# A change to a kernel

A Trainium2 kernel in raw Bass. Each change is traced through the code before it is run; then its result is given, and at the end why.

## The inputs

From the reference program:

~~~python
kernel_name = 'mk_conv_attn_hybrid_d4_conv_nchw512_r2_e3ce12'
~~~

The reference program's inputs, by name, type and shape:

~~~text
x: float32 [4, 256, 32, 32]
L0_conv_g_w: float32 [1, 256]
L0_conv_g_b: float32 [1]
L0_conv_theta_w: float32 [1, 256]
L0_conv_theta_b: float32 [1]
L0_conv_phi_w: float32 [1, 256]
L0_conv_phi_b: float32 [1]
L0_conv_w_w: float32 [256, 1]
L0_conv_w_b: float32 [256]
L0_conv_bn_gamma: float32 [256]
L0_conv_bn_beta: float32 [256]
L0_conv_bn_mean: float32 [256]
L0_conv_bn_var: float32 [256]
L0_conv_fc1_w: float32 [32, 256]
L0_conv_fc2_w: float32 [256, 32]
L1_conv_Wq: float32 [256, 256]
L1_conv_Wkv: float32 [512, 256]
L1_conv_Wo: float32 [256, 256]
L1_conv_bo: float32 [256]
L2_attn_ip_w: float32 [256, 256]
L2_attn_ip_b: float32 [256]
L2_attn_fw_ln_g: float32 [2, 256]
L2_attn_fw_ln_b: float32 [2, 256]
L2_attn_fw_slow_w: float32 [2, 776, 256]
L2_attn_fw_out_w: float32 [2, 256, 256]
L2_attn_ff_ln_g: float32 [256]
L2_attn_ff_ln_b: float32 [256]
L2_attn_ff_w1: float32 [1024, 256]
L2_attn_ff_b1: float32 [1024]
L2_attn_ff_w2: float32 [256, 1024]
L2_attn_ff_b2: float32 [256]
L2_ffn_input_patterns: float32 [1024, 256]
L2_ffn_process_input_weights: float32 [512, 1024]
L2_ffn_process_values: float32 [512, 128]
L2_ffn_output_input_weights: float32 [1024, 128]
L2_ffn_output_patterns: float32 [1024, 256]
L3_attn_w_qkv: float32 [256, 768]
L3_attn_conv_w: float32 [8, 8]
L3_attn_conv_b: float32 [8]
L3_attn_bn_gamma: float32 [8]
L3_attn_bn_beta: float32 [8]
L3_attn_w_out: float32 [256, 256]
L3_attn_b_out: float32 [256]
L3_ffn_w1: float32 [8, 256, 512]
L3_ffn_b1: float32 [8, 512]
L3_ffn_w2: float32 [8, 512, 256]
L3_ffn_b2: float32 [8, 256]
L3_ffn_wg: float32 [256, 8]
L3_ffn_bg: float32 [8]
~~~

## The kernel

This version passes the check below. Parts that the changes do not touch are left out, as marked.

~~~python
from contextlib import ExitStack
import concourse.bass as bass
from concourse import mybir
ALU = mybir.AluOpType
ACT = mybir.ActivationFunctionType
AX = mybir.AxisListType
F32 = mybir.dt.float32
P = 128
B, C, HW = 4, 256, 1024
T = B * HW
CH = C // P
GROUP = 512
NG = T // GROUP
TILE = 128
NT = T // TILE
HEADS, DH = 8, 32
EPS = 1e-5
VEC = {n: i for i, n in enumerate([
# ... lines 19 to 24 left out
        self.eng, self.sem, self.n = eng, sem, 0
# ... lines 26 to 42 left out
class Core:
    def __init__(self, nc, ctx, d):
        self.nc, self.ctx, self.d, self.sems = nc, ctx, d, []
        self.X = self.sb("X", [P, CH, T])
# ... lines 47 to 50 left out
        self.psum = ctx.enter_context(nc.psum_tensor("psum", [P, 8, 512], F32))
        self.bank = [self.psum[:, i, :] for i in range(8)]
    def sb(self, name, shape, ctx=None):
        return (ctx or self.ctx).enter_context(self.nc.sbuf_tensor(name, shape, F32))
    def sem(self, name):
        self.sems.append(self.nc.alloc_semaphore(name=name))
        return self.sems[-1]
    @staticmethod
    def credit(eng, sem, n):
        eng.sem_inc(sem, n)
# ... lines 61 to 64 left out
    def const(self, name, lo=0, hi=P):
        return self.K[lo:hi, CONST[name], :]
    def load_table(self, act, func):
        act.activation(self.warm[:, self.warmed:self.warmed + 1], self.K[:, 0, 0:1], func)
        self.warmed += 1
    def vec(self, name, half):
        return self.V[:, VEC[name], half:half + 1]
# ... lines 72 to 77 left out
        def _(sp):
            sp.dma_start(k.K[:, :, :], d["const"]).then_inc(s, 16)
            sp.dma_start(k.V[:, :, :], d["vec"]).then_inc(s, 16)
            for h in range(CH):
                sp.dma_start(k.X[:, h, :].rearrange("p (b n) -> p b n", b=B),
                             d["x"][:, P * h:P * h + P, :].rearrange("b p n -> p b n")).then_inc(s, 16)
            sp.wait_ge(s, 16 * (2 + CH))
@stage
def conv_stage(k):
    nc, d, X = k.nc, k.d, k.X
    W = 14
    R = 32
    with ExitStack() as ctx:
        sb = lambda n, s: k.sb(n, s, ctx)
# ... lines 92 to 98 left out
        TH = sb("c_TH", [P, 2, HW])
# ... lines 100 to 119 left out
        s_w, s_map, s_th, s_pool, s_fc1, s_hid, s_fc2, s_exp, s_gst, s_gavg, s_gvar, s_gsd, s_pg, s_joint = (
            k.sem("s_c_" + n) for n in "w map th pool fc1 hid fc2 exp gst gavg gvar gsd pg joint".split())
        s_var, s_std, s_vps, s_vm, s_ops, s_om, s_dch = (
            k.sem("s_c_" + n) for n in "var std vps vm ops om dch".split())
        bank = k.bank
        with nc.Block() as block:
            @block.sync
            def _(sp):
                sp.dma_start(rep[:, :, :, :], d["rep"]).then_inc(s_w, 16)
                sp.dma_start(rep_b[:, :], d["rep_b"]).then_inc(s_w, 16)
                sp.dma_start(fc1[:, :, :], d["fc1"]).then_inc(s_w, 16)
                sp.dma_start(fc2[:, :], d["fc2"]).then_inc(s_w, 16)
                sp.dma_start(wv[:, :, :], d["wv"]).then_inc(s_w, 16)
                sp.dma_start(wo[:, :, :], d["wo"]).then_inc(s_w, 16)
            @block.tensor
            def _(pe):
# ... lines 136 to 159 left out
                def average(b):
                    pe.wait_ge(s_gst, b + 1)
                    at = 16 + 2 * CH * b
# ... lines 163 to 187 left out
            def _(act):
# ... lines 189 to 191 left out
                def take(b):
                    act.wait_ge(s_map, b + 1)
                    if b >= 2:
                        act.wait_ge(s_pool, b - 1)
                    for n in range(2):
                        act.activation(G[:, b % 2, 512 * n:512 * n + 512], bank[3 * n + 2][:, :], ACT.Identity,
                                       bias=rep_b[:, 2:3])
                        last = act.activation(TH[:, b % 2, 512 * n:512 * n + 512], bank[3 * n][:, :], ACT.Identity,
                                              bias=rep_b[:, 0:1])
                    last.then_inc(s_th, 1)
# ... lines 202 to 226 left out
            def _(dve):
                own = Steps(dve, s_dch)
                vec = lambda n: k.V[:, VEC[n], :]
# ... lines 230 to 274 left out
                def group(b):
                    at = 16 + 2 * CH * b
# ... lines 277 to 280 left out
                    dve.tensor_scalar(gv[:, b, 1, :], gv[:, b, 0, :], EPS, None, ALU.add).then_inc(s_gvar, 1)
# ... lines 282 to 314 left out
                for b in range(B):
                    for h in range(CH):
                        xs = X[:, h, b * HW:(b + 1) * HW].rearrange("p (r w) -> p r w", r=32)
                        o = om[:, h, b, :].rearrange("p (r w) -> p r w", r=W).unsqueeze(3).broadcast_to([P, W, W, 2])
                        for r in range(2):
                            v = xs[:, 2 + r:30:2, 2:30].rearrange("p r (w c) -> p r w c", c=2)
                            last = dve.tensor_tensor(v, v, o, ALU.add)
                last.then_inc(s_dch, 1)
                dve.wait_ge(s_dch, own.n + 1)
@stage
def norm_stage(k, name, src, dst, gain=None, shift=None):
    nc = k.nc
    SET = NG // 2
    with ExitStack() as ctx:
        sq = k.sb(f"{name}_sq", [P, SET, CH, GROUP], ctx)
        std = k.sb(f"{name}_std", [P, 2, GROUP], ctx)
        rstd = k.sb(f"{name}_rstd", [P, 2, GROUP], ctx)
        eps = k.sb(f"{name}_eps", [P, 1], ctx)
        s_eps, s_mean, s_cen, s_sq, s_msq, s_std, s_rstd, s_bc, s_out, s_shift = (
            k.sem(f"s_{name}_{n}") for n in "eps mean cen sq msq std rstd bc out shift".split())
        bank = k.bank
        at = lambda ap, g: ap[:, :, GROUP * g:GROUP * g + GROUP]
        both = lambda ap: ap.unsqueeze(1).broadcast_to([P, CH, GROUP])
        quarter = lambda j: slice(32 * j, 32 * j + 32)
        wide = lambda g: bank[4 + g % SET]
        with nc.Block() as block:
            @block.gpsimd
            def _(pool):
                pool.memset(eps[:, :], EPS).then_inc(s_eps, 1)
            @block.tensor
            def _(pe):
                def mean(g):
                    if g >= 2:
                        pe.wait_ge(s_cen, g - 1)
# ... lines 349 to 352 left out
                def squares(b):
                    pe.wait_ge(s_sq, SET * b + SET)
                    for h in range(CH):
                        for j in range(SET):
                            mm = pe.matmul(bank[2 + b][quarter(j), :], k.const("ones")[:, 0:32], sq[:, j, h, :],
                                           start=(h == 0), stop=(h == CH - 1))
                    mm.then_inc(s_msq, 1)
                def spread(b):
                    pe.wait_ge(s_rstd, b + 1)
                    for j in range(SET):
                        if b:
                            pe.wait_ge(s_out, j + 1)
                        pe.matmul(wide(j), k.const("ident")[quarter(j), 32 * j:32 * j + 1].broadcast_to([32, P]),
                                  rstd[quarter(j), b, :], start=True, stop=True).then_inc(s_bc, 1)
                for g in range(SET + 1):
                    mean(g)
                pe.wait_ge(s_eps, 1)
# ... lines 370 to 376 left out
            def _(act):
                k.load_table(act, ACT.Sqrt)
                act.wait_ge(s_eps, 1)
                def square(g):
                    act.wait_ge(s_cen, g + 1)
                    act.activation(sq[:, g % SET, :, :], at(dst, g), ACT.Square).then_inc(s_sq, 1)
                def root(b):
                    act.wait_ge(s_msq, b + 1)
                    act.activation(std[:, b, :], bank[2 + b], ACT.Sqrt, bias=eps[:, :]).then_inc(s_std, 1)
                def move(g):
                    if shift is not None:
                        act.wait_ge(s_out, g + 1)
                        for h in range(CH):
                            to = at(dst, g)[:, h, :]
                            act.activation(to, to, ACT.Identity, bias=k.vec(shift, h)).then_inc(s_shift, 1)
                for b in range(2):
                    for g in range(SET * b, SET * b + SET):
                        square(g)
                    root(b)
                for g in range(NG):
                    move(g)
                if shift is not None:
                    act.wait_ge(s_shift, NG * CH)
            @block.vector
            def _(dve):
                def centre(g):
                    dve.wait_ge(s_mean, g + 1)
                    dve.tensor_tensor(at(dst, g), at(src, g), both(bank[g % 2]), ALU.subtract).then_inc(s_cen, 1)
                def invert(b):
                    dve.wait_ge(s_std, b + 1)
                    dve.reciprocal(rstd[:, b, :], std[:, b, :]).then_inc(s_rstd, 1)
                def scale(g):
                    dve.wait_ge(s_bc, g + 1)
                    dve.wait_ge(s_cen, g + 1)
                    if gain is None:
                        dve.tensor_tensor(at(dst, g), at(dst, g), both(wide(g)), ALU.mult).then_inc(s_out, 1)
                    else:
                        for h in range(CH):
                            to = at(dst, g)[:, h, :]
                            last = dve.scalar_tensor_tensor(to, to, k.vec(gain, h), wide(g), ALU.mult, ALU.mult)
                        last.then_inc(s_out, 1)
                for g in range(SET + 1):
                    centre(g)
                invert(0)
                for g in range(SET + 1, NG):
                    centre(g)
                for g in range(SET):
                    scale(g)
                invert(1)
                for g in range(SET, NG):
# ... lines 427 to 470 stand in the diff
    FF = 1024
    FT = FF // P
    with ExitStack() as ctx:
        w1 = k.sb("ff_w1", [P, CH, FF], ctx)
# ... lines 475 to 481 stand in the diff
            def _(sp):
                sp.dma_start(w1[:, :, :], d["ff_w1"]).then_inc(s_w, 16)
                sp.dma_start(w2[:, :, :], d["ff_w2"]).then_inc(s_w, 16)
                sp.dma_start(b1[:, :], d["ff_b1"]).then_inc(s_w, 16)
            @block.tensor
            def _(pe):
                pe.wait_ge(s_w, 48)
                with pe.Fori(0, NG // 2) as i:
                    for u in range(2):
                        for f in range(FT):
                            if f >= 4:
                                pe.wait_ge(s_relu, i * 2 * FT + u * FT + f - 3)
                            for h in range(CH):
                                mm = pe.matmul(bank[f % 4][:, :], w1[:, h, P * f:P * f + P],
                                               H[:, h, bass.ds(i * 2 * GROUP + u * GROUP, GROUP)],
                                               start=(h == 0), stop=(h == CH - 1))
                            mm.then_inc(s_up, 1)
                        pe.wait_ge(s_relu, i * 2 * FT + (u + 1) * FT)
                        pe.wait_ge(s_out, i * 4 + 2 * u + 2)
                        for o in range(CH):
                            for f in range(FT):
                                mm = pe.matmul(bank[4 + 2 * u + o][:, :], w2[:, f, P * o:P * o + P],
                                               hid[:, u, f, :], start=(f == 0), stop=(f == FT - 1))
                            mm.then_inc(s_down, 1)
            @block.scalar
            def _(act):
                act.wait_ge(s_w, 48)
                with act.Fori(0, NG // 2) as i:
                    for u in range(2):
                        for f in range(FT):
                            act.wait_ge(s_up, i * 2 * FT + u * FT + f + 1)
                            act.activation(hid[:, u, f, :], bank[f % 4][:, :], ACT.Relu,
                                           bias=b1[:, f:f + 1]).then_inc(s_relu, 1)
            @block.vector
            def _(dve):
                k.credit(dve, s_out, 4)
                with dve.Fori(0, NG // 2) as i:
                    for u in range(2):
                        for o in range(CH):
                            dve.wait_ge(s_down, i * 4 + 2 * u + o + 1)
# ... lines 522 to 528 stand in the diff
    n_ = f"fw{layer}"
    QKN = 2 * C
    LEN = TILE // B
    with ExitStack() as ctx:
        sb = lambda n, s: k.sb(f"{n_}_{n}", s, ctx)
        w = sb("w", [P, CH, 3 * C + HEADS])
        stage = sb("stage", [P, CH, TILE])
        mx = sb("mx", [P, 16]); sm = sb("sm", [P, 16]); rs = sb("rs", [P, 16])
        dif = sb("dif", [P, QKN]); ex = sb("ex", [P, QKN])
        q = sb("q", [P, C]); kk = sb("kk", [P, C])
        eb = sb("eb", [P, 3, HEADS])
        rhs = sb("rhs", [P, 2, C]); held = sb("held", [P, 2, C])
        tr = sb("tr", [P, 3, 2, TILE])
        compact = lambda n: sb(n, [P, HEADS, DH])
        l8, l8t, bg, loff, z1, z2, tt, z3, l2 = (compact(n) for n in "l8 l8t bg loff z1 z2 tt z3 l2".split())
# ... lines 544 to 552 left out
        names = ("w staged pj0 pj1 dif exp qk tr trc ga gb bg l8 qm lo t l2 tt z nt y r0 ap rk pu pt ptc "
                 "o ra u ui m fin hold okk oq om late zero in zx go dch").split()
        (s_w, s_staged, s_pj0, s_pj1, s_dif, s_exp, s_qk, s_tr, s_trc, s_ga, s_gb, s_bg, s_l8, s_qm, s_lo,
         s_t, s_l2, s_tt, s_z, s_nt, s_y, s_r0, s_ap, s_rk, s_pu, s_pt, s_ptc,
         s_o, s_ra, s_u, s_ui, s_m, s_fin, s_hold, s_okk, s_oq, s_om, s_late, s_zero, s_in, s_zx, s_go, s_dch) = (k.sem(f"s_{n_}_{n}") for n in names)
        bank, psum = k.bank, k.psum
        rows = lambda c: slice(32 * c, 32 * c + 32)
        flat = lambda ap: ap.rearrange("p h j -> p (h j)")
        pair = lambda c: slice(32 * (c % 2), 32 * (c % 2) + 32)
        place = lambda g, j: 4 * (j % 2) + 2 * g + j // 2
        tokens = lambda i: H[:, :, :].rearrange("p h (b n) -> p h b n", b=B)[:, :, :, bass.ds(i * LEN, LEN)]
        def bodies(body, eng, start=None):
            for i in range(3):
                body(i, True, i >= 1, i >= 2, False)
            with eng.Fori(3, NT) as i:
# ... lines 568 to 576 left out
        with nc.Block() as block:
            @block.sync
            def _(sp):
                sp.dma_start(w[:, :, :], d[f"slow{layer}"]).then_inc(s_w, 16)
# ... lines 581 to 601 left out
            def _(pool):
                off = k.const("off")[:, 0:DH].unsqueeze(1).broadcast_to([P, HEADS, DH])
                def fetch(i):
                    pool.tensor_copy(stage[:, :, :].rearrange("p h (b n) -> p h b n", b=B), tokens(i)).then_inc(s_staged, 1)
# ... lines 606 to 625 left out
            def _(pe):
# ... lines 627 to 631 left out
                def turn():
                    for c in range(2):
                        to = slice(P * c, P * c + P)
# ... lines 635 to 638 left out
                def gram(half, sig):
                    for g in range(2):
                        for c in range(4):
                            for jb in range(2):
                                j = 2 * half + jb
                                at = 96 * (2 * g + half)
# ... lines 645 to 663 left out
                def read_state():
                    for c in range(B):
                        for g in range(2):
                            for j in range(4):
                                at = 256 + P * g + 32 * c
# ... lines 669 to 672 left out
                def inside():
                    for g in range(2):
                        for j in range(4):
                            at, n = 256 + P * g, place(g, j)
                            pe.matmul(bank[6][rows(j), at:at + P], U[:, n, :], intra[:, n, :], start=False, stop=(g == 1))
                def through_state(half):
                    for g in range(2):
                        for c in range(B):
                            for jb in range(2):
                                j = 2 * half + jb
                                at = 32 * (2 * g + half)
# ... lines 684 to 687 left out
                def new_state(half):
                    for c in (2 * half, 2 * half + 1):
                        for g in range(2):
                            for j in range(4):
                                at = 64 * half + 32 * g
# ... lines 693 to 797 left out
            def _(act):
                def spread(to, of, scale, sig, at=rows):
                    for c in range(4):
                        last = act.activation(to[rows(c), :, at(c)], of[rows(c), :, :], ACT.Copy, scale=scale)
                    last.then_inc(sig, 1)
                def body(i, new, inv, sol, rec):
# ... lines 804 to 809 left out
                    if inv:
# ... lines 811 to 813 left out
                        act.activation(flat(l2[:, :, :]), bank[5][:, 0:C], ACT.Copy).then_inc(s_l2, 1)
                    if new:
# ... lines 816 to 818 left out
                        act.activation(eb[:, 0, :], bank[1][:, C:C + HEADS], ACT.Exp, scale=-1.0).then_inc(s_exp, 1)
# ... lines 820 to 822 left out
                    if inv:
                        act.wait_ge(s_t, v * 5 + 3)
                        act.activation(flat(tt[:, :, :]), bank[5][:, 0:C], ACT.Copy).then_inc(s_tt, 1)
                    if new:
# ... lines 827 to 831 left out
                        act.activation(tr[:, 1:3, :, :], bank[3][:, :].rearrange("p (y g t) -> p y g t", y=2, g=2),
                                       ACT.Copy).then_inc(s_trc, 1)
# ... lines 834 to 838 left out
                    if rec:
                        act.wait_ge(s_m, r + 2)
                        act.activation(tokens(r), bank[6][:, 256:512].rearrange("p (g b t) -> p g b t", g=2, b=B),
                                       ACT.Copy).then_inc(s_fin, 1)
                    if sol:
# ... lines 844 to 846 left out
                        act.activation(pkt[:, :], bank[2][:, 0:C], ACT.Copy).then_inc(s_ptc, 1)
# ... lines 848 to 858 left out
            def _(dve):
                own = Steps(dve, s_dch)
                groups = lambda ap: ap.rearrange("p (g e) -> p g e", e=DH)
                wide = lambda ap, n: ap.unsqueeze(2).broadcast_to([P, n, DH])
# ... lines 863 to 865 left out
                def less_max(i):
                    dve.wait_ge(s_pj0, i + 1)
                    own.done(dve.tensor_reduce(mx[:, :], groups(bank[0][:, :]), AX.X, ALU.max))
                    dve.tensor_tensor(groups(dif[:, :]), groups(bank[0][:, :]), wide(mx[:, :], 16),
                                      ALU.subtract).then_inc(s_dif, 1)
# ... lines 871 to 910 left out
                def corrected(r):
                    dve.wait_ge(s_ra, r * 2 + 2)
                    dve.tensor_tensor(U[:, :, :].rearrange("p (b m) e -> p b (m e)", b=2),
                                      pu[:, :, :].rearrange("p (b m) e -> p b (m e)", b=2),
                                      psum[:, 6:8, 0:128], ALU.subtract).then_inc(s_u, 1)
# ... lines 916 to 935 left out
                def factor(i, n, to, before):
                    dve.wait_ge(s_t, i * 5 + n)
                    dve.tensor_tensor(to[:, :, :], result, before[:, :, :], ALU.add).then_inc(s_z, 1)
                def body(i, new, inv, sol, rec):
# ... lines 940 to 952 left out
                        factor(v, 2, z2, z1)
                    if new:
                        softmax(i)
                    if sol:
                        solution(s, 1)
                    if inv:
                        if since(i, 2):
                            dve.wait_ge(s_y, v)
                        factor(v, 4, z3, z2)
                    if rec:
                        state(r)
                    if sol:
# ... lines 965 to 993 stand in the diff
    FAR = 2.0 ** 100
    N_IN, N_PROC, N_OUT, D_PV = 1024, 512, 1024, 128
    LAYERS = ((N_IN, 128, 2), (N_PROC, 64, 2), (N_OUT, 128, 3))
    LANES = 4
    SET_OUT = (2, 1, 0, 2)
    EACH = 3 * NT // 2 // LANES
    NJ = LANES * (EACH + max(SET_OUT))
    lane = lambda j: j % LANES
    turn_of = lambda j: j // LANES - SET_OUT[lane(j)]
    real = lambda j: 0 <= j < NJ and 0 <= turn_of(j) < EACH
    layer = lambda j: turn_of(j) % 3
    tile = lambda j, u: 2 * (LANES * (turn_of(j) // 3) + lane(j)) + u
    with ExitStack() as ctx:
        sb = lambda n, s: k.sb(f"pt_{n}", s, ctx)
# ... lines 1008 to 1023 left out
        off = sb("off", [P, 2]); half = sb("half", [P, 2]); gain = sb("gain", [P, 2]); shift = sb("shift", [P, 2])
        at = sb("at", [P, 2]); mine = sb("mine", [P, 2, 8]); best = sb("best", [P, 2, 8]); kth = sb("kth", [P, 2, 2])
# ... lines 1026 to 1028 left out
        (s_w, s_num, s_a, s_g, s_k, s_t, s_tc, s_ag, s_agc, s_y, s_yc, s_cnt, s_begun, s_trial, s_top, s_ex,
         s_dch, s_pch) = (k.sem(f"s_pt_{n}") for n in (
             "w num a g k t tc ag agc y yc cnt begun trial top ex dch pch").split())
        bank, psum = k.bank, k.psum
        flat = lambda ap: ap.rearrange("p b n -> p (b n)")
        FIRST, IN, PROC, OUT = -1, 0, 1, 2
        SLOTS = range(-1, NJ + 3)
        def turned(s):
            return layer(s - 3) if real(s - 3) else FIRST
        def makes(s):
            return real(s + 1)
        def counting(s):
            return [(j, c) for j, c in ((s, 0), (s - 1, 2), (s, 1))
                    if real(j) and c < LAYERS[layer(j)][2]]
# ... lines 1043 to 1055 left out
        with nc.Block() as block:
            @block.sync
            def _(sp):
                sp.dma_start(w_in[:, :, :], d["pt_in"]).then_inc(s_w, 16)
                sp.dma_start(start[:, :, :, :], d["pt_start"]).then_inc(s_num, 16)
                sp.dma_start(num[:, :, :], d["pt_num"]).then_inc(s_num, 16)
                sp.wait_ge(s_w, 16)
                for to, n in ((w_proc, "pt_proc"), (w_val, "pt_val"), (w_out, "pt_out")):
                    sp.dma_start(to[:, :, :], d[n]).then_inc(s_w, 16)
                sp.dma_start(w_oi[:, :], d["pt_oi"]).then_inc(s_w, 16)
            @block.gpsimd
            def _(pool):
# ... lines 1068 to 1077 left out
                def narrow(j, c):
# ... lines 1079 to 1096 left out
                    pool.tensor_tensor(tb[:, n, :, 0], ends[0], ends[1], ALU.subtract).then_inc(s_trial, 1)
# ... lines 1098 to 1187 left out
            def _(act):
                def gelu(s, u):
# ... lines 1190 to 1193 left out
                    src = bank[4 + u] if layer(j) == PROC else flat(psum[:, 4 * u:4 * u + 2, :])
                    act.activation(acts[:, lane(j), u, 0:LAYERS[layer(j)][0]], src, ACT.Gelu,
                                   accum_out=total[:, lane(j), u:u + 1]).then_inc(s_g, 1)
                def turned_copy(s, u):
# ... lines 1198 to 1200 left out
                    src = bank[6 + u] if kind == PROC else flat(psum[:, (2, 0)[u]:(4, 2)[u], :]) if kind == IN else (
# ... lines 1202 to 1204 left out
                def count(s, at):
# ... lines 1206 to 1213 left out
                    for u in range(2):
                        if n_count[j, c] > 1:
                            act.wait_ge(s_cnt, 2 * n_count[j, c] - 3 + u)
                        act.activation(signs[:, u, 0:n], acts[:, lane(j), u, 0:n], ACT.Sign,
                                       bias=tb[:, lane(j), u, 0:1],
                                       accum_out=tb[:, lane(j), u, 1:2]).then_inc(s_cnt, 1)
                def weights(s):
# ... lines 1221 to 1223 left out
                    for u in range(2):
                        act.wait_ge(s_top, n_top(j, u))
                        act.activation(ex[:, u, :], acts[:, lane(j), u, 0:N_PROC], ACT.Exp,
                                       bias=top[:, u:u + 1]).then_inc(s_ex, 1)
# ... lines 1228 to 1346 left out
        def _(pe):
            for u in range(2):
                mm = pe.matmul(k.bank[0][0:1, 0:1], unsure[:, u:u + 1], k.const("one")[:, 0:1], start=(u == 0),
                               stop=(u == 1))
            mm.then_inc(s_sum, 1)
        @block.vector
        def _(dve):
            dve.wait_ge(s_sum, 1)
            dve.tensor_copy(flag[:, :], k.bank[0][0:1, 0:1]).then_inc(s_flag, 1)
            dve.wait_ge(s_flag, 1)
# ... lines 1357 to 1363 left out
        sb = lambda n, s: k.sb(f"ps_{n}", s, ctx)
# ... lines 1365 to 1369 left out
        stage = sb("stage", [P, CH, TILE])
# ... lines 1371 to 1378 left out
        bank, psum = k.bank, k.psum
        with nc.Block() as block:
            @block.sync
            def _(sp):
                for to, n in ((w_in, "pt_in"), (w_proc, "pt_proc"), (w_val, "pt_val"), (w_out, "pt_out")):
                    sp.dma_start(to[:, :, :], d[n]).then_inc(s_w, 16)
                sp.dma_start(w_oi[:, :], d["pt_oi"]).then_inc(s_w, 16)
            @block.gpsimd
            def _(pool):
                with pool.Fori(0, NT) as i:
                    pool.wait_ge(s_a, i + 1)
                    pool.tensor_copy(stage[:, :, :], H[:, :, bass.ds(i * TILE, TILE)]).then_inc(s_staged, 1)
# ... lines 1391 to 1460 left out
                def take(n, count, first=None):
                    own.done(dve.memset(best[:, :], 0.0))
                    for r in range(count // 8):
                        src = (left if r else acts)[:, 0:n]
                        own.done(dve.max(best[:, :], src))
                        if r == 0 and first is not None:
                            first()
                        own.done(dve.match_replace(left[:, 0:n], best[:, :], src, TAKEN))
# ... lines 1469 to 1492 left out
def head_mixing_stage(k, H):
    nc, d = k.nc, k.d
    QT_, QB = 16, 128
# ... lines 1496 to 1498 left out
    NPAIR = HEADS // 2
    TI = NB * NQ
    SCALE = float(DH) ** -0.5
    with ExitStack() as ctx:
        sb = lambda n, s: k.sb(f"hm_{n}", s, ctx)
# ... lines 1504 to 1521 left out
        sums = sb("sums", [P, 1])
# ... lines 1523 to 1530 left out
        bank, psum = k.bank, k.psum
        flat2 = lambda ap: ap.rearrange("p b n -> p (b n)")
        with nc.Block() as block:
            @block.sync
            def _(sp):
                sp.dma_start(wq[:, :, :, :], d["hm_wq"]).then_inc(s_w, 16)
                sp.dma_start(w[:, :, :], d["hm_w"]).then_inc(s_w, 16)
                sp.dma_start(wcol[:, :], d["hm_wcol"]).then_inc(s_w, 16)
                sp.dma_start(wrow[:, :, :], d["hm_wrow"]).then_inc(s_w, 16)
                sp.dma_start(qmask[:, :, :], d["hm_qmask"]).then_inc(s_w, 16)
                sp.dma_start(cbcol[:, :], d["hm_cbcol"]).then_inc(s_w, 16)
                sp.dma_start(lane[:, :, :], d["hm_lane"]).then_inc(s_w, 16)
# ... lines 1543 to 1690 left out
                    def squares(i, u):
                        act.wait_ge(s_cp, b * TI + i + 2)
                        act.activation(junk[:, :], Aq[:, u, :], ACT.Square,
                                       accum_out=ssq[:, bass.ds(b * TI + i, 1)]).then_inc(s_sq, 1)
# ... lines 1695 to 1731 left out
            def _(dve):
# ... lines 1733 to 1816 left out
                for h in range(CH):
                    for b in range(B):
                        to = H[:, h, HW * b:HW * b + HW]
# ... lines 1820 to 1822 left out
def expert_stage(k, H):
    nc, d, X = k.nc, k.d, k.X
    E, F = 8, 512
    FT = F // P
    NH = 2
    TPH = NT // NH
    NS = TPH * 2 + E
    S = NS * NH
# ... lines 1831 to 1833 left out
    with ExitStack() as ctx:
        sb = lambda n, s: k.sb(f"ex_{n}", s, ctx)
# ... lines 1836 to 1839 left out
        before = sb("before", [P, P])
# ... lines 1841 to 1849 left out
        at = ctx.enter_context(nc.sbuf_tensor("ex_at", [P, 2, NT], U32))
# ... lines 1851 to 1862 left out
        s_x, s_st, s_got = ([k.sem(f"s_ex_{n}{r}") for r in range(4)] for n in ("x", "st", "got"))
        bank = k.bank
# ... lines 1865 to 1869 left out
        with nc.Block() as block:
# ... lines 1871 to 1930 left out
            def _(pe):
# ... lines 1932 to 1958 left out
                def up(s, u):
# ... lines 1960 to 1971 left out
                def down(s, u):
# ... lines 1973 to 2017 left out
            def _(act):
                for hh in range(NH):
                    act.wait_ge(s_sub, hh + 1)
                    act.activation(ge[:, TPH * hh:TPH * hh + TPH, :], cmp_[:, :, :], ACT.Exp).then_inc(s_exp, 1)
                    for i in range(TPH * hh, TPH * hh + TPH):
                        act.wait_ge(s_tt, i + 1)
                        act.activation(home(i), bank[i % 4][:, 0:C], ACT.Copy).then_inc(s_ttc, 1)
                act.wait_ge(s_wz, 64)
                act.wait_ge(s_place, 2)
                with act.Fori(0, S // 2) as j:
                    for u in range(2):
                        s = j * 2 + u
                        e = act.value_load(owner[0:1, bass.ds(s, 1)], min_val=0, max_val=E - 1)
                        act.wait_ge(s_turn, s + 1)
                        for f in range(FT):
                            last = act.activation(ht[:, u, f, :], bank[4 + u][:, P * f:P * f + P], ACT.Relu,
                                                  bias=b1[:, bass.ds(e, 1), f])
                        last.then_inc(s_relu, 1)
            @block.vector
            def _(dve):
                own = Steps(dve, s_dch)
                dve.wait_ge(s_w, 64)
                wide = lambda ap: ap.unsqueeze(2).broadcast_to([P, TPH, E])
                def route(hh):
# ... lines 2042 to 2047 left out
                    dve.tensor_tensor(cmp_[:, :, :], l, wide(m1[:, :]), ALU.subtract).then_inc(s_sub, 1)
# ... lines 2049 to 2107 left out
                def hidden(s, u):
                    dve.wait_ge(s_up, s + 1)
                    dve.tensor_copy(hs[:, u, :], bank[2 + u]).then_inc(s_h, 1)
                def result(s, j, r, first):
                    e = dve.value_load(owner[0:1, bass.ds(s, 1)], min_val=0, max_val=E - 1)
                    dve.wait_ge(s_down, s + 1)
# ... lines 2114 to 2117 left out
                def weigh(i, n, q):
                    u = q % 2
                    dve.wait_ge(s_got[q], n)
                    dve.tensor_scalar(acc[:, u, :], got[:, q, 0, :], gate[:, 0, bass.ds(i, 1)], None,
                                      ALU.mult).then_inc(s_half, 1)
                    dve.wait_ge(s_half, i + 1)
                    dve.scalar_tensor_tensor(acc[:, u, :], got[:, q, 1, :], gate[:, 1, bass.ds(i, 1)], acc[:, u, :],
                                             ALU.mult, ALU.add).then_inc(s_acc, 1)
                def add(i):
                    dve.wait_ge(s_fold, i + 1)
                    to = X[:, :, bass.ds(i * P, P)]
                    dve.tensor_tensor(to, to, bank[7][:, 0:C].rearrange("p (h n) -> p h n", h=CH),
                                      ALU.add).then_inc(s_out, 1)
                def four(j, first=False, tile=None, last=False):
                    for r in range(4):
                        s, u = j * 4 + r, r % 2
                        if not (last and r >= 2):
                            spread(s + 2, u)
                        if not (last and r == 3):
                            hidden(s + 1, 1 - u)
                        result(s, j, r, first)
                        if tile is not None and u == 0:
                            weigh(tile + r // 2, j * 32 - NJ * 32, r // 2)
                        if tile is not None and u:
                            add(tile + r // 2)
                k.credit(dve, s_y, 1)
                k.credit(dve, s_out, 1)
# ... lines 2145 to 2151 left out
                with dve.Fori(1, NJ + 1) as j:
                    four(j)
                with dve.Fori(NJ + 1, 2 * NJ - 1) as j:
                    four(j, tile=j * 2 - 2 * (NJ + 1))
                four(2 * NJ - 1, last=True)
                for i in range(TPH, NT):
                    n = 32 * ((i - TPH) // 4 + 1)
                    weigh(i, n + (TPH * 16 if i % 4 < 2 else 0), i % 4)
                    if i > TPH:
                        add(i - 1)
                add(NT - 1)
                dve.wait_ge(s_out, NT + 1)
def pattern_layer(k, H):
# ... lines 2165 to 2171 stand in the diff
        with k.nc.If(rows > 0):
# ... lines 2173 to 2179 stand in the diff
    s = k.sem("s_stored")
    src = k.X if src is None else src
    with nc.Block() as block:
        @block.sync
        def _(sp):
            for h in range(CH):
                sp.dma_start(out[:, P * h:P * h + P, :].rearrange("b p n -> p b n"),
                             src[:, h, :].rearrange("p (b n) -> p b n", b=B)).then_inc(s, 16)
            sp.wait_ge(s, 16 * CH)
def program(nc, d, out):
    with ExitStack() as ctx:
        k = Core(nc, ctx, d)
        load_stage(k)
        conv_stage(k)
# ... lines 2194 to 2203 stand in the diff
    import numpy as np
    i, j = np.arange(P)[:, None], np.arange(P)[None, :]
    same = lambda n: i // n == j // n
    m = {
        "ident": i == j,
        "ones": np.full((P, P), 1.0 / C),
        "gn_avg": same(8) / 8.0,
        "mkron": (i % 16) == (j % 16),
        "one": np.ones((P, P)),
    }
    r, c = i % 32, np.arange(32)[None, :]
    eight = r // 8 == c // 8
# ... lines 2216 to 2218 left out
def layout(inputs):
    import numpy as np
    a = {n: np.asarray(v) for n, v in inputs.items()}
    halves = lambda v: v.reshape(CH, P).T
    rows = lambda w: w.reshape(w.shape[0] // P, P, w.shape[1]).transpose(1, 0, 2)
    per_head = lambda v: np.repeat(v, DH)
    v = {
        "w_w": a["L0_conv_w_w"][:, 0], "w_b": a["L0_conv_w_b"], "bn_gamma": a["L0_conv_bn_gamma"],
        "bn_beta": a["L0_conv_bn_beta"], "bn_mean": a["L0_conv_bn_mean"], "bn_var": a["L0_conv_bn_var"],
        "bo": a["L1_conv_bo"], "ip_b": a["L2_attn_ip_b"],
        "fw_g0": a["L2_attn_fw_ln_g"][0], "fw_b0": a["L2_attn_fw_ln_b"][0],
        "fw_g1": a["L2_attn_fw_ln_g"][1], "fw_b1": a["L2_attn_fw_ln_b"][1],
        "ff_g": a["L2_attn_ff_ln_g"], "ff_b": a["L2_attn_ff_ln_b"], "ff_b2": a["L2_attn_ff_b2"],
        "b_out": a["L3_attn_b_out"], "bn3_gamma": per_head(a["L3_attn_bn_gamma"]),
# ... lines 2233 to 2235 left out
    out = {
        "x": a["x"].reshape(B, C, HW),
        "const": constants(),
        "vec": np.stack([halves(v[n]) for n in VEC], 1),
        "rep": np.stack(rep, 1),
        "rep_b": np.repeat(np.concatenate([a[f"L0_conv_{n}_b"] for n in ("theta", "phi", "g")])[None], P, 0),
        "fc1": rows(a["L0_conv_fc1_w"].T),
        "fc2": a["L0_conv_fc2_w"].T,
        "wv": rows(a["L1_conv_Wkv"][C:].T),
        "wo": rows(a["L1_conv_Wo"].T),
    }
    out["ip"] = rows(a["L2_attn_ip_w"].T)
    for n in range(2):
        w = a["L2_attn_fw_slow_w"][n].reshape(HEADS, 3 * DH + 1, C)
        cols = [w[:, DH * q:DH * q + DH].reshape(C, C) for q in range(3)] + [w[:, 3 * DH]]
        out[f"slow{n}"] = rows(np.concatenate(cols, 0).T)
# ... lines 2252 to 2255 left out
    for row, (n, keep, slope) in enumerate(((1024, 128, 2.884), (512, 64, 2.884), (1024, 128, 3.3))):
# ... lines 2257 to 2300 left out
~~~

## The check

Each version is built for the chip and then run in the instruction-level simulator with its race detector on. The run must end, and the outputs must be finite and agree with the reference within bounds. A version can fail by a data race, a semaphore race, a deadlock, NaN or inf, wrong values, a read of memory that it has not written, or a refusal by the build. The simulator fills memory that was never written with NaN and refuses most reads of bytes that still belong to an earlier tile. The race detector takes semaphore waits and drains, with what follows from them, as order. Queue order serves between TensorE's matmuls and transposes, except in the row-tile case below; on another engine it does not order a compute instruction's write after an earlier compute instruction's read, whatever the distance. It also counts as data races, when nothing orders them, two engines on one PSUM bank and 32-partition quadrant, reads included; two matmuls from different row tiles of one tiling mode into one bank and quadrant; and two Pool instructions in which different Q7 cores both read or both write the same 16 partitions, the cores being counted from each operand's start partition. A wait on an engine's compute instruction covers its earlier compute instructions. Most reads of SBUF or PSUM bytes last written under another tensor's name are refused, padding included.

## Change 1, to the kernel above

~~~diff
--- before.py
+++ after.py
@@ -427,44 +427,167 @@
                     scale(g)
                 dve.wait_ge(s_out, NG)
 @stage
-def dense_stage(k, name, w_dram, src, dst, bias=None, add=False):
+def dense_norm_stage(k, name, dst, to, w_dram=None, bias=None, add=None, gain=None, shift=None):
     nc = k.nc
+    NS, HALF = NG // 2, GROUP // 2
     with ExitStack() as ctx:
         w = k.sb(f"{name}_w", [P, CH, C], ctx)
-        s_w, s_mm, s_out = (k.sem(f"s_{name}_{n}") for n in "w mm out".split())
+        sq = k.sb(f"{name}_sq", [P, 2, CH, GROUP], ctx)
+        mrow = k.sb(f"{name}_mrow", [P, 2, HALF], ctx)
+        std = k.sb(f"{name}_std", [P, 2, HALF], ctx)
+        rstd = k.sb(f"{name}_rstd", [P, 2, HALF], ctx)
+        eps = k.sb(f"{name}_eps", [P, 1], ctx)
+        s_w, s_eps, s_mm, s_ev, s_mq, s_mrow, s_bm, s_cen, s_sq, s_msq, s_std, s_rstd, s_br, s_out, s_shift = (
+            k.sem(f"s_{name}_{n}")
+            for n in "w eps mm ev mq mrow bm cen sq msq std rstd br out shift".split())
         bank = k.bank
+        at = lambda ap, g: ap[:, :, GROUP * g:GROUP * g + GROUP]
+        both = lambda ap: ap.unsqueeze(1).broadcast_to([P, CH, GROUP])
+        quarter = lambda j: slice(32 * j, 32 * j + 32)
+        part = lambda j: slice(HALF * (j % 2), HALF * (j % 2) + HALF)
+        pair = lambda j: slice(64 * (j // 2), 64 * (j // 2) + 64)
         with nc.Block() as block:
             @block.sync
             def _(sp):
-                sp.dma_start(w[:, :, :], w_dram).then_inc(s_w, 16)
+                if w_dram is not None:
+                    sp.dma_start(w[:, :, :], w_dram).then_inc(s_w, 16)
+                    sp.wait_ge(s_w, 16)
+            @block.gpsimd
+            def _(pool):
+                pool.memset(eps[:, :], EPS).then_inc(s_eps, 1)
             @block.tensor
             def _(pe):
-                pe.wait_ge(s_w, 16)
-                with pe.Fori(0, NG // 2) as i:
-                    for u in range(2):
-                        pe.wait_ge(s_out, i * 4 + 2 * u + 2)
-                        for o in range(CH):
-                            for h in range(CH):
-                                mm = pe.matmul(bank[2 * u + o][:, :], w[:, h, P * o:P * o + P],
-                                               src[:, h, bass.ds(i * 2 * GROUP + u * GROUP, GROUP)],
-                                               start=(h == 0), stop=(h == CH - 1))
-                            mm.then_inc(s_mm, 1)
+                def dense(g, o):
+                    if w_dram is None or g >= NG:
+                        return
+                    if g:
+                        pe.wait_ge(s_ev, 2 * (g - 1) + o + 1)
+                    for h in range(CH):
+                        mm = pe.matmul(bank[o], w[:, h, P * o:P * o + P], to[:, h, GROUP * g:GROUP * g + GROUP],
+                                       start=(h == 0), stop=(h == CH - 1))
+                    mm.then_inc(s_mm, 1)
+                def means(s):
+                    pe.wait_ge(s_ev, 4 * s + 4)
+                    for h in range(CH):
+                        for j in range(4):
+                            lo = GROUP * 2 * s + HALF * j
+                            mm = pe.matmul(bank[2][quarter(j), 0:HALF], k.const("ones")[:, 0:32], dst[:, h, lo:lo + HALF],
+                                           start=(h == 0), stop=(h == CH - 1))
+                    mm.then_inc(s_mq, 1)
+                def spread_means(s):
+                    pe.wait_ge(s_mrow, s + 1)
+                    if s:
+                        pe.wait_ge(s_cen, 2 * s)
+                    for j in (0, 2, 1, 3):
+                        mm = pe.matmul(bank[4 + j // 2][:, part(j)],
+                                       k.const("ident")[pair(j), 32 * j:32 * j + 1].broadcast_to([64, P]),
+                                       mrow[pair(j), s % 2, :], start=True, stop=True)
+                    mm.then_inc(s_bm, 1)
+                def squares(s):
+                    pe.wait_ge(s_sq, 2 * s + 2)
+                    for h in range(CH):
+                        for j in range(4):
+                            mm = pe.matmul(bank[3][quarter(j), 0:HALF], k.const("ones")[:, 0:32], sq[:, j // 2, h, part(j)],
+                                           start=(h == 0), stop=(h == CH - 1))
+                    mm.then_inc(s_msq, 1)
+                def spread_roots(s):
+                    pe.wait_ge(s_rstd, s + 1)
+                    if s:
+                        pe.wait_ge(s_out, 2 * s)
+                    for j in (0, 2, 1, 3):
+                        mm = pe.matmul(bank[6 + j // 2][:, part(j)],
+                                       k.const("ident")[pair(j), 32 * j:32 * j + 1].broadcast_to([64, P]),
+                                       rstd[pair(j), s % 2, :], start=True, stop=True)
+                    mm.then_inc(s_br, 1)
+                if w_dram is not None:
+                    pe.wait_ge(s_w, 16)
+                pe.wait_ge(s_eps, 1)
+                for t in range(NS + 2):
+                    dense(2 * t, 0)
+                    if 1 <= t <= NS:
+                        means(t - 1)
+                    dense(2 * t, 1)
+                    if 1 <= t <= NS:
+                        spread_means(t - 1)
+                    if t >= 2:
+                        spread_roots(t - 2)
+                    dense(2 * t + 1, 0)
+                    dense(2 * t + 1, 1)
+                    if 1 <= t <= NS:
+                        squares(t - 1)
+            @block.scalar
+            def _(act):
+                k.load_table(act, ACT.Sqrt)
+                act.wait_ge(s_eps, 1)
+                def square(g):
+                    act.wait_ge(s_cen, g + 1)
+                    act.activation(sq[:, g % 2, :, :], at(to, g), ACT.Square).then_inc(s_sq, 1)
+                def move(g):
+                    if shift is not None:
+                        act.wait_ge(s_out, g + 1)
+                        for h in range(CH):
+                            ap = at(to, g)[:, h, :]
+                            act.activation(ap, ap, ACT.Identity, bias=k.vec(shift, h)).then_inc(s_shift, 1)
+                for t in range(1, NS + 2):
+                    if t <= NS:
+                        s = t - 1
+                        act.wait_ge(s_mq, s + 1)
+                        act.activation(mrow[:, s % 2, :], bank[2][:, 0:HALF], ACT.Copy).then_inc(s_mrow, 1)
+                        square(2 * s)
+                        square(2 * s + 1)
+                        act.wait_ge(s_msq, s + 1)
+                        act.activation(std[:, s % 2, :], bank[3][:, 0:HALF], ACT.Sqrt, bias=eps[:, :]).then_inc(s_std, 1)
+                    if t >= 2:
+                        move(2 * t - 4)
+                        move(2 * t - 3)
+                if shift is not None:
+                    act.wait_ge(s_shift, NG * CH)
             @block.vector
             def _(dve):
-                k.credit(dve, s_out, 4)
-                with dve.Fori(0, NG // 2) as i:
-                    for u in range(2):
-                        for o in range(CH):
-                            dve.wait_ge(s_mm, i * 4 + 2 * u + o + 1)
-                            to = dst[:, o, bass.ds(i * 2 * GROUP + u * GROUP, GROUP)]
-                            if add:
-                                dve.scalar_tensor_tensor(to, bank[2 * u + o][:, :],
-                                                         k.vec(bias, o) if bias else 0.0, to,
-                                                         ALU.add, ALU.add).then_inc(s_out, 1)
-                            else:
-                                dve.tensor_scalar(to, bank[2 * u + o][:, :], k.vec(bias, o), None,
-                                                  ALU.add).then_inc(s_out, 1)
-                dve.wait_ge(s_out, 2 * NG + 4)
+                def take(g, o):
+                    if g >= NG:
+                        return
+                    ap = at(dst, g)[:, o, :]
+                    if w_dram is None:
+                        dve.tensor_tensor(ap, ap, at(to, g)[:, o, :], ALU.add).then_inc(s_ev, 1)
+                        return
+                    dve.wait_ge(s_mm, 2 * g + o + 1)
+                    if add:
+                        dve.scalar_tensor_tensor(ap, bank[o], k.vec(bias, o) if bias else 0.0, ap,
+                                                 ALU.add, ALU.add).then_inc(s_ev, 1)
+                    else:
+                        dve.tensor_scalar(ap, bank[o], k.vec(bias, o), None, ALU.add).then_inc(s_ev, 1)
+                def centre(g):
+                    dve.wait_ge(s_bm, g // 2 + 1)
+                    dve.tensor_tensor(at(to, g), at(dst, g), both(bank[4 + g % 2]), ALU.subtract).then_inc(s_cen, 1)
+                def invert(s):
+                    dve.wait_ge(s_std, s + 1)
+                    dve.reciprocal(rstd[:, s % 2, :], std[:, s % 2, :]).then_inc(s_rstd, 1)
+                def scale(g):
+                    dve.wait_ge(s_br, g // 2 + 1)
+                    wide = bank[6 + g % 2]
+                    if gain is None:
+                        dve.tensor_tensor(at(to, g), at(to, g), both(wide), ALU.mult).then_inc(s_out, 1)
+                    else:
+                        for h in range(CH):
+                            ap = at(to, g)[:, h, :]
+                            last = dve.scalar_tensor_tensor(ap, ap, k.vec(gain, h), wide, ALU.mult, ALU.mult)
+                        last.then_inc(s_out, 1)
+                for t in range(NS + 2):
+                    if t >= 2:
+                        invert(t - 2)
+                    take(2 * t, 0)
+                    take(2 * t, 1)
+                    if 1 <= t <= NS:
+                        centre(2 * t - 2)
+                        centre(2 * t - 1)
+                    take(2 * t + 1, 0)
+                    if t >= 2:
+                        scale(2 * t - 4)
+                    take(2 * t + 1, 1)
+                    if t >= 2:
+                        scale(2 * t - 3)
+                dve.wait_ge(s_out, NG)
 @stage
 def ffn_stage(k, H, Y):
     nc, d = k.nc, k.d
@@ -475,7 +598,7 @@
         w2 = k.sb("ff_w2", [P, FT, C], ctx)
         b1 = k.sb("ff_b1", [P, FT], ctx)
         hid = k.sb("ff_hid", [P, 2, FT, GROUP], ctx)
-        s_w, s_up, s_relu, s_down, s_out = (k.sem(f"s_ff_{n}") for n in "w up relu down out".split())
+        s_w, s_up, s_relu, s_down, s_out, s_x = (k.sem(f"s_ff_{n}") for n in "w up relu down out x".split())
         bank = k.bank
         with nc.Block() as block:
             @block.sync
@@ -522,7 +645,11 @@
                             to = Y[:, o, bass.ds(i * 2 * GROUP + u * GROUP, GROUP)]
                             dve.scalar_tensor_tensor(to, bank[4 + 2 * u + o][:, :], k.vec("ff_b2", o), to,
                                                      ALU.add, ALU.add).then_inc(s_out, 1)
+                            dve.wait_ge(s_out, i * 4 + 2 * u + o + 5)
+                            sum_to = k.X[:, o, bass.ds(i * 2 * GROUP + u * GROUP, GROUP)]
+                            dve.tensor_tensor(sum_to, sum_to, to, ALU.add).then_inc(s_x, 1)
                 dve.wait_ge(s_out, 2 * NG + 4)
+                dve.wait_ge(s_x, 2 * NG)
 @stage
 def fast_weight_stage(k, layer, H):
     nc, d = k.nc, k.d
@@ -965,29 +1092,17 @@
                         solved(s)
                 dve.memset(M[:, :, :, :, :].rearrange("p b s g e -> p (b s g e)"), 0.0).then_inc(s_m, 1)
                 bodies(body, dve, own.clear)
-@stage
-def add_stage(k, name, dst, src):
-    nc = k.nc
-    s = k.sem(f"s_{name}_add")
-    with nc.Block() as block:
-        @block.vector
-        def _(dve):
-            for h in range(CH):
-                dve.tensor_tensor(dst[:, h, :], dst[:, h, :], src[:, h, 0:T], ALU.add).then_inc(s, 1)
-            dve.wait_ge(s, CH)
 def fast_weight_layer(k, H):
     with ExitStack() as ctx:
         Y = k.sb("Y", [P, CH, T], ctx)
         norm_stage(k, "ln2", k.X, H)
-        dense_stage(k, "ip", k.d["ip"], H, Y, bias="ip_b")
-        for layer in range(2):
-            norm_stage(k, f"lnf{layer}", Y, H, f"fw_g{layer}", f"fw_b{layer}")
-            fast_weight_stage(k, layer, H)
-            dense_stage(k, f"fo{layer}", k.d[f"fo{layer}"], H, Y, add=True)
-            if layer == 0:
-                norm_stage(k, "lnff", Y, H, "ff_g", "ff_b")
-                ffn_stage(k, H, Y)
-        add_stage(k, "l2", k.X, Y)
+        dense_norm_stage(k, "ip", Y, H, k.d["ip"], bias="ip_b", gain="fw_g0", shift="fw_b0")
+        fast_weight_stage(k, 0, H)
+        dense_norm_stage(k, "fo0", Y, H, k.d["fo0"], add=True, gain="ff_g", shift="ff_b")
+        ffn_stage(k, H, Y)
+        norm_stage(k, "lnf1", Y, H, "fw_g1", "fw_b1")
+        fast_weight_stage(k, 1, H)
+    dense_norm_stage(k, "fo1", k.X, H, k.d["fo1"], add=True)
 @stage
 def pattern_stage(k, H, unsure):
     nc, d = k.nc, k.d
@@ -2165,7 +2280,6 @@
     with ExitStack() as ctx:
         unsure = k.sb("unsure", [P, 2], ctx)
         flag = ctx.enter_context(k.nc.sbuf_tensor("flag", [1, 1], mybir.dt.int32))
-        norm_stage(k, "ln3", k.X, H)
         pattern_stage(k, H, unsure)
         unsure_stage(k, unsure, flag)
         rows = k.nc.values_load(flag[:, :], min_val=0, max_val=2 ** 20)
@@ -2173,7 +2287,7 @@
             k.nc.all_engine_barrier()
             norm_stage(k, "ln3s", k.X, H)
             search_stage(k, H)
-    add_stage(k, "l3", k.X, H)
+    dense_norm_stage(k, "ln4", k.X, H)
 @stage
 def store_stage(k, out, src=None):
     nc = k.nc
@@ -2194,10 +2308,8 @@
         H = k.sb("H", [P, CH, T])
         fast_weight_layer(k, H)
         pattern_layer(k, H)
-        norm_stage(k, "ln4", k.X, H)
         head_mixing_stage(k, H)
-        dense_stage(k, "ho", k.d["hm_out"], H, k.X, bias="b_out", add=True)
-        norm_stage(k, "ln5", k.X, H)
+        dense_norm_stage(k, "ho", k.X, H, k.d["hm_out"], bias="b_out", add=True)
         expert_stage(k, H)
         store_stage(k, out)
 def constants():
~~~

### Trace

1. The diff in order.
- `dense_stage` becomes `dense_norm_stage`. It adds `sq`, `mrow`, `std`, `rstd` and `eps`, and now has 15 semaphores. Banks 0-1 hold the dense result, 2 the means, 3 the squares, 4-5 the spread means and 6-7 the spread roots.
- `ffn_stage` adds `s_x` and `X += Y` in the DVE loop.
- `add_stage` goes, and `fast_weight_layer` is rewired, with "fo1" adding straight into X.
- `pattern_layer` loses "ln3", and "ln4" replaces the addition.
- `program` loses "ln4" and "ln5", and "ho" takes over.

2. Dataflow. The old path was Y after the FFN, plus fo1·H, and then X += Y. The new path does X += Y in the FFN, then X += fo1·H. `lnf1` still reads Y after its FFN update. "fo1" leaves H = norm(X), which was "ln3". "ln4" with no weight does X += H and H = norm(X), after the `If`. "ho" adds `b_out` and leaves the former "ln5" in H for the experts. The gains of "ip" (`fw_g0`) and "fo0" (`ff_g`) match the old `lnf0` and `lnff`. Only the rounding order of one sum moves.

3. Dense handshake. `s_mm` after (g,o) is 2g+o+1. `take(g,o)` waits for exactly that and raises `s_ev` to the same number. `dense(g,o)` waits `2 * (g - 1) + o + 1`, which is `take(g-1,o)`, the last reader of bank o. For g=0 there is no wait, and nothing in this block has read the banks. Group 5: `dense(5,1)` waits 10 = `take(4,1)`. Bank o is never read while it is written.

4. PE against DVE, by trips, with NG=8 and NS=4.
- t=0: four dense pieces and four takes alternate; `s_ev` ends at 4.
- t=1: `dense(2,0)` waits 3, `means(0)` waits 4, `dense(2,1)` waits 4. `spread_means(0)` waits `s_mrow` 1 from ACT. `dense(3,0)` and `dense(3,1)` wait 5 and 6, which are takes placed before `centre(0)` on DVE. `squares(0)` then waits `s_sq` 2, which needs the two centres, and they need only `s_bm` 1.
- t=2: DVE `invert(0)` waits `s_std` 1, met from ACT's t=1. `dense(4,0)` waits 7, `means(1)` waits 8; `spread_means(1)` needs `s_cen` 2; `spread_roots(0)` needs `s_rstd` 1. DVE `scale(0)` comes after `take(5,0)`; `dense(5,0)` waits 9 and `dense(5,1)` waits 10, both earlier takes. ACT does the Sqrt for s=1 after `squares(1)` and then moves on `s_out` 1 and 2.
- t=3: `dense(6,0)` waits 11 = `take(5,0)`, and `means(2)` waits 12 = `take(5,1)`.
- t=4: dense and take return; `means(3)` waits 16.
- t=5: `spread_roots(3)` waits `s_out` 6 = `scale(5)` from t=4. The final `s_out` is 8.
No cycle appears.

5. Can `centre` overwrite H while PE still reads it as the dense operand? `centre(2s)` waits `s_bm` s+1. The increment sits on the last matmul of `spread_means(s)`, which is queued behind `dense(2s+1,1)`; matmuls complete in program order, as the Trainium skill's TensorE page states. So those reads are over. In weightless "ln4" the reader is DVE itself in `take`. The write then follows `s_ev` → `means` → `s_mq` → ACT → `s_mrow` → `spread_means` → `s_bm`, so a real wait orders it.

6. Reuse of the small buffers.
- Bank 2: `means(s)` follows `spread_means(s-1)`, which waited for ACT's copy.
- `mrow[s%2]`: ACT's wait on `s_mq` covers `spread_means(s-2)`.
- Bank 3: `squares(s)` is queued after `spread_roots(s-1)`, whose `s_rstd` wait follows DVE's wait on `s_std` s.
- `std[s%2]`: the same chain covers `invert(s-2)`.
- `sq`: `square(2s)` comes after ACT's wait for `s_msq` s.
- `rstd[s%2]`: before `invert(s)` at t=s+2, DVE waited `s_br` s in the scales of t=s+1, past `spread_roots(s-2)`.
- Banks 4-5 are guarded by `s_cen` 2s, and 6-7 by `s_out` 2s.

7. Row tiles. The spreads take 64-row operands. j=0 and j=1 use rows 0-63 into bank 4 (or 6), j=2 and j=3 use rows 64-127 into bank 5 (or 7). So no bank gets two row tiles, which the PSUM page of the Trainium skill forbids at once. Does the second `start=True` in bank 4 harm the first half? It clears bits, not data, and neither half accumulates further. In `means` and `squares` each accumulation group owns its own quadrant.

8. Values. The identity column 32j has its one at row 32j, inside `pair(j)` for 0, 32, 64 and 96. All 128 rows of `mrow` and `rstd` are written, so the zero weights meet finite numbers. `means` quarter j covers tokens 1024s+256j; `sq[:, j // 2, h, part(j)]` covers the same tokens, and bank 4+j//2 with `part(j)` lines up with `bank[4 + g % 2]`.

9. `scale(g)` and `move(g)`. `s_br` follows `s_rstd`, `s_std`, `s_msq` and `s_sq`, so ACT's square has read H and the centre has landed. `move` waits `s_out` g+1, and `s_shift` totals 16 = NG·CH. Each DVE instruction takes one PSUM tensor input at most; GpSimd only writes `eps` in SBUF.

10. FFN. The credit is 4; after piece (i,u,o) `s_out` is 4i+2u+o+5, exactly the new wait, so `to` is complete before X's addition reads it. X is touched by no other instruction of that block, and each piece covers its own range. `s_x` ends at 16 = `2 * NG`. The PE waits on `s_out` are unchanged.

11. Space and warm columns. The new stage takes 2+8+2+2+2 = 16 KiB plus `eps`, less than the 24 KiB of `norm_stage`. Y is gone before "fo1". `load_table` ran in 8 norm stages before (ln2, lnf0, lnff, lnf1, ln3, ln3s, ln4, ln5). Now it is ln2, ip, fo0, lnf1, fo1, ln3s, ln4, ho: again 8, so `warm` needs no more columns. The `stage` decorator is left out; nothing is claimed of it.

12. Weightless "ln4": `w` is neither loaded nor read, and the sync body is empty. `pe.wait_ge(s_w, 16)` is guarded by the same condition, so no wait lacks its increment.

13. Weighing. The riskiest access is `centre` writing H over dense's operand, closed by `dve.wait_ge(s_bm, g // 2 + 1)`. Next is the shared-bank spread, closed by `pair(j)` with `bank[4 + j // 2]`. Small rounding shifts could touch top-k choices, but at the level of ordinary fp32 noise. The forecast is a pass.

Verdict before the run: it passes the check (chance of passing: 88 in 100).

### Result

The version passed the check. It also gave the right result on a Trainium2 chip.

## Why change 1 passed

A near version failed with a data race:

~~~text
PsumBankConflict: PSUM bank conflict (core 0): PE WRITE(psum) and the earlier PE WRITE(psum) both use PSUM bank 4, partitions 0-31, and nothing orders them: the earlier instruction is PE instruction #145 and engine PE is only synchronized with PE instructions through #142. PSUM collision: two Tensor Engine matmuls from different row tiles (stationary operands at SBUF partitions 0 and 64, tiling mode 32x128) write the same PSUM bank quadrant (partitions 0-127 and 0-127) without ordering. The PE array runs different row tiles of one tiling mode concurrently; on trn2 this is NRT error 1004 (PSUM_COLLISION) at 4 or more fp32 columns per matmul and silently wrong sums at 1-2 columns.
[cut]
~~~

From that version to this one:

~~~diff
--- before.py
+++ after.py
@@ -445,5 +445,6 @@
         both = lambda ap: ap.unsqueeze(1).broadcast_to([P, CH, GROUP])
         quarter = lambda j: slice(32 * j, 32 * j + 32)
-        part = lambda j: slice(HALF * (j // 2), HALF * (j // 2) + HALF)
+        part = lambda j: slice(HALF * (j % 2), HALF * (j % 2) + HALF)
+        pair = lambda j: slice(64 * (j // 2), 64 * (j // 2) + 64)
         with nc.Block() as block:
             @block.sync
@@ -470,5 +471,5 @@
                     for h in range(CH):
                         for j in range(4):
-                            lo = GROUP * (2 * s + j % 2) + HALF * (j // 2)
+                            lo = GROUP * 2 * s + HALF * j
                             mm = pe.matmul(bank[2][quarter(j), 0:HALF], k.const("ones")[:, 0:32], dst[:, h, lo:lo + HALF],
                                            start=(h == 0), stop=(h == CH - 1))
@@ -478,8 +479,8 @@
                     if s:
                         pe.wait_ge(s_cen, 2 * s)
-                    for j in range(4):
-                        mm = pe.matmul(bank[4 + j % 2][:, part(j)],
-                                       k.const("ident")[quarter(j), 32 * j:32 * j + 1].broadcast_to([32, P]),
-                                       mrow[quarter(j), s % 2, :], start=True, stop=True)
+                    for j in (0, 2, 1, 3):
+                        mm = pe.matmul(bank[4 + j // 2][:, part(j)],
+                                       k.const("ident")[pair(j), 32 * j:32 * j + 1].broadcast_to([64, P]),
+                                       mrow[pair(j), s % 2, :], start=True, stop=True)
                     mm.then_inc(s_bm, 1)
                 def squares(s):
@@ -487,5 +488,5 @@
                     for h in range(CH):
                         for j in range(4):
-                            mm = pe.matmul(bank[3][quarter(j), 0:HALF], k.const("ones")[:, 0:32], sq[:, j % 2, h, part(j)],
+                            mm = pe.matmul(bank[3][quarter(j), 0:HALF], k.const("ones")[:, 0:32], sq[:, j // 2, h, part(j)],
                                            start=(h == 0), stop=(h == CH - 1))
                     mm.then_inc(s_msq, 1)
@@ -494,8 +495,8 @@
                     if s:
                         pe.wait_ge(s_out, 2 * s)
-                    for j in range(4):
-                        mm = pe.matmul(bank[6 + j % 2][:, part(j)],
-                                       k.const("ident")[quarter(j), 32 * j:32 * j + 1].broadcast_to([32, P]),
-                                       rstd[quarter(j), s % 2, :], start=True, stop=True)
+                    for j in (0, 2, 1, 3):
+                        mm = pe.matmul(bank[6 + j // 2][:, part(j)],
+                                       k.const("ident")[pair(j), 32 * j:32 * j + 1].broadcast_to([64, P]),
+                                       rstd[pair(j), s % 2, :], start=True, stop=True)
                     mm.then_inc(s_br, 1)
                 if w_dram is not None:
~~~

The easiest place to break was `spread_means` and `spread_roots`, where four small matmuls fill two banks in halves. The PSUM page, and the message with it, give the rule: two matmuls from different row tiles of one tiling mode may not write one bank and quadrant unordered, and PE queue order does not help there.

In the near version `bank[4 + j % 2]` with 32-row operands at `quarter(j)` sent j=0 (SBUF partition 0) and j=2 (partition 64) to bank 4. The message names exactly these starts, mode 32x128 and bank 4. PE was synchronized only through #142, so nothing ordered the write against #145. By the code, `bank[6 + j % 2]` in `spread_roots` had the same fault; the run stopped before showing it.

Now `pair(j)` makes the operands 64 rows, and `bank[4 + j // 2]` gives rows 0-63 to bank 4 and rows 64-127 to bank 5; banks 6 and 7 are filled likewise. The two writers of a bank share a row tile. The identity column `32 * j` still selects row 32j, and the other 63 rows meet zeros and finite values. `lo = GROUP * 2 * s + HALF * j` and `sq[:, j // 2, h, part(j)]` follow the new placement, so tokens and halves agree.

The trace in hindsight. The forecast was right. Step 7 decided it: it asked the row-tile question and closed it with the 64-row operands and the bank choice, and step 8 closed the values that go with it. Step 13 ranked `centre` over the dense operand first and put this place second; the near run shows the second was the one that had broken. The result settles the open doubt in step 13 about fp32 rounding and top-k choices, for the inputs run. Step 11's warm-column count rests partly on left-out lines, since the width of `warm` is not printed, and the `stage` decorator was rightly left open; the build accepted both.

To carry over. When a change splits TensorE operands by partition and packs several outputs into shared PSUM banks, list for each bank and quadrant the stationary operand's start row and height, and check that unordered writers of one tiling mode come from one row tile.
